# Regrouping the visual-norm matmuls with the cosine matmuls, relaxing waits at the end of the context phase, and a tighter even-slot count for the expert loop

A Trainium2 kernel in raw Bass, reviewed for correctness before it was run.

## The reference

~~~python
import numpy as np
import jax
import jax.numpy as jnp
def _softmax(x, axis=-1):
    return jax.nn.softmax(x, axis=axis)
def _gelu(x):
    return jax.nn.gelu(x, approximate=True)
def _silu(x):
    return jax.nn.silu(x)
def _sigmoid(x):
    return jax.nn.sigmoid(x)
def _layernorm(x, axis=-1, eps=1e-05):
    m = jnp.mean(x, axis=axis, keepdims=True)
    v = jnp.var(x, axis=axis, keepdims=True)
    return (x - m) / jnp.sqrt(v + eps)
def _scatter_add(tgt, idx, src, axis=0):
    return tgt.at[idx].add(src)
def _segment_sum(src, seg, n):
    return jax.ops.segment_sum(src, seg, n)
kernel_name = 'mk_perceiver_d1_seqx_r4_e1e522'
def setup_inputs(seed: int=0):
    np.random.seed(seed)
    _w = jnp.asarray
    def _rec_inputs():
        import jax
        import jax.numpy as jnp
        _rk = jax.random.key(seed)
        x = -0.0003929 + 0.9999 * jax.random.normal(jax.random.fold_in(_rk, 1), (64, 64, 256), jnp.float32)
        _lenS = 64 - jax.random.randint(jax.random.fold_in(_rk, 7), (64,), 0, max(1, 64 // 4) + 1, jnp.int32)
        _lenS2 = 256 - jax.random.randint(jax.random.fold_in(_rk, 8), (64,), 0, max(1, 256 // 4) + 1, jnp.int32)
        _ctx_768P = jax.random.normal(jax.random.fold_in(_rk, 11), (64, 16, 192), jnp.float32)
        _ctx_768c = jax.random.dirichlet(jax.random.fold_in(_rk, 511), 0.3 * jnp.ones((16,), jnp.float32), (64, 256))
        _ctx_768t = jnp.einsum('bsk,bkd->bsd', _ctx_768c, _ctx_768P)
        _ctx_768t = _ctx_768t * jax.lax.rsqrt(jnp.mean(jnp.square(_ctx_768t)) + 1e-12) * 0.953939
        ctx_768 = -7.36909e-05 + 0.999899 * (_ctx_768t + 0.3 * jax.random.normal(jax.random.fold_in(_rk, 611), (64, 256, 192), jnp.float32))
        return (x, ctx_768)
    x, ctx_768 = _rec_inputs()
    def _L0_xattn_setup():
        import jax, jax.numpy as jnp
        import numpy as np
        EPS = 1e-08
        key = jax.random.key(seed)
        kv, kt, k1, k2, k3, k4 = jax.random.split(key, 6)
        B, S = (16, 256)
        VD, TD, H = (256, 192, 128)
        visual_features = jax.random.normal(kv, (B, S, VD), dtype=jnp.float32)
        text_features = jax.random.normal(kt, (B, S, TD), dtype=jnp.float32)
        Wv = jax.random.normal(k1, (H, VD), dtype=jnp.float32) * (1.0 / np.sqrt(VD))
        bv = jax.random.normal(k2, (H,), dtype=jnp.float32) * 0.01
        Wt = jax.random.normal(k3, (H, TD), dtype=jnp.float32) * (1.0 / np.sqrt(TD))
        bt = jax.random.normal(k4, (H,), dtype=jnp.float32) * 0.01
        return {'visual_features': visual_features, 'text_features': text_features, 'Wv': Wv, 'bv': bv, 'Wt': Wt, 'bt': bt}
    _L0_xattn_all = _L0_xattn_setup()
    _L0_xattn_in = {k: v for k, v in _L0_xattn_all.items() if k in ('Wv', 'bv', 'Wt', 'bt')}
    del _L0_xattn_all
    def _L0_attn_setup():
        import jax, jax.numpy as jnp
        import numpy as np
        D_MODEL = 256
        NUM_HEADS = 16
        HEAD_DIM = D_MODEL // NUM_HEADS
        B, S = (2, 512)
        EPS = 1e-08
        key = jax.random.key(seed)
        ks = jax.random.split(key, 9)
        sc = 1.0 / np.sqrt(D_MODEL)
        return {'x': jax.random.normal(ks[0], (B, S, D_MODEL), jnp.float32), 'wq': jax.random.normal(ks[1], (D_MODEL, D_MODEL), jnp.float32) * sc, 'bq': jax.random.normal(ks[2], (D_MODEL,), jnp.float32) * 0.01, 'wk': jax.random.normal(ks[3], (D_MODEL, D_MODEL), jnp.float32) * sc, 'bk': jax.random.normal(ks[4], (D_MODEL,), jnp.float32) * 0.01, 'wv': jax.random.normal(ks[5], (D_MODEL, D_MODEL), jnp.float32) * sc, 'bv': jax.random.normal(ks[6], (D_MODEL,), jnp.float32) * 0.01, 'wo': jax.random.normal(ks[7], (D_MODEL, D_MODEL), jnp.float32) * sc, 'bo': jax.random.normal(ks[8], (D_MODEL,), jnp.float32) * 0.01}
    _L0_attn_all = _L0_attn_setup()
    _L0_attn_in = {k: v for k, v in _L0_attn_all.items() if k in ('wq', 'bq', 'wk', 'bk', 'wv', 'bv', 'wo', 'bo')}
    del _L0_attn_all
    def _L0_ffn_setup():
        import jax, jax.numpy as jnp
        import numpy as np
        B, S, D, E, F = (2, 512, 256, 14, 512)
        key = jax.random.key(seed)
        k = jax.random.split(key, 4)
        h = jax.random.normal(k[0], (B, S, D), dtype=jnp.float32)
        router_w = jax.random.normal(k[1], (D, E), dtype=jnp.float32) * 0.02
        w1 = jax.random.uniform(k[2], (E, D, F), dtype=jnp.float32, minval=-1.0, maxval=1.0) * float(np.sqrt(6.0 / D))
        w2 = jax.random.uniform(k[3], (E, F, D), dtype=jnp.float32, minval=-1.0, maxval=1.0) * float(np.sqrt(6.0 / F))
        b1 = jnp.zeros((E, F), dtype=jnp.float32)
        b2 = jnp.zeros((E, D), dtype=jnp.float32)
        return {'h': h, 'router_w': router_w, 'w1': w1, 'b1': b1, 'w2': w2, 'b2': b2}
    _L0_ffn_all = _L0_ffn_setup()
    _L0_ffn_in = {k: v for k, v in _L0_ffn_all.items() if k in ('router_w', 'w1', 'b1', 'w2', 'b2')}
    del _L0_ffn_all
    return {'x': x, 'ctx_768': ctx_768, 'L0_xattn_Wv': _L0_xattn_in['Wv'], 'L0_xattn_bv': _L0_xattn_in['bv'], 'L0_xattn_Wt': _L0_xattn_in['Wt'], 'L0_xattn_bt': _L0_xattn_in['bt'], 'L0_attn_wq': _L0_attn_in['wq'], 'L0_attn_bq': _L0_attn_in['bq'], 'L0_attn_wk': _L0_attn_in['wk'], 'L0_attn_bk': _L0_attn_in['bk'], 'L0_attn_wv': _L0_attn_in['wv'], 'L0_attn_bv': _L0_attn_in['bv'], 'L0_attn_wo': _L0_attn_in['wo'], 'L0_attn_bo': _L0_attn_in['bo'], 'L0_ffn_router_w': _L0_ffn_in['router_w'], 'L0_ffn_w1': _L0_ffn_in['w1'], 'L0_ffn_b1': _L0_ffn_in['b1'], 'L0_ffn_w2': _L0_ffn_in['w2'], 'L0_ffn_b2': _L0_ffn_in['b2']}
def reference(x, ctx_768, L0_xattn_Wv, L0_xattn_bv, L0_xattn_Wt, L0_xattn_bt, L0_attn_wq, L0_attn_bq, L0_attn_wk, L0_attn_bk, L0_attn_wv, L0_attn_bv, L0_attn_wo, L0_attn_bo, L0_ffn_router_w, L0_ffn_w1, L0_ffn_b1, L0_ffn_w2, L0_ffn_b2):
    import jax
    import jax.numpy as jnp
    def _L0_xattn_ref(visual_features, text_features, Wv, bv, Wt, bt):
        import jax, jax.numpy as jnp
        import numpy as np
        EPS = 1e-08
        v = jnp.einsum('bsd,hd->bsh', visual_features, Wv) + bv
        t = jnp.einsum('bsd,hd->bsh', text_features, Wt) + bt
        dots = jnp.einsum('bih,bjh->bij', v, t)
        vn = jnp.linalg.norm(v, axis=-1)
        tn = jnp.linalg.norm(t, axis=-1)
        denom = jnp.maximum(vn[:, :, None] * tn[:, None, :], EPS)
        return dots / denom
    def _L0_attn_ref(x, wq, bq, wk, bk, wv, bv, wo, bo):
        import jax, jax.numpy as jnp
        import numpy as np
        D_MODEL = 256
        NUM_HEADS = 16
        HEAD_DIM = D_MODEL // NUM_HEADS
        B, S = (2, 512)
        EPS = 1e-08
        b, s, d = x.shape
        h, hd = (NUM_HEADS, HEAD_DIM)
        def proj(w, bias):
            return (jnp.einsum('bsd,ed->bse', x, w) + bias).reshape(b, s, h, hd).transpose(0, 2, 1, 3)
        q = proj(wq, bq)
        k = proj(wk, bk)
        v = proj(wv, bv)
        scores = jnp.einsum('bhqd,bhkd->bhqk', q, k) / np.sqrt(hd)
        attn = jax.nn.softmax(scores, axis=-1)
        o = jnp.einsum('bhqk,bhkd->bhqd', attn, v)
        v_norm_sq = jnp.sum(v * v, axis=-1, keepdims=True)
        align = jnp.sum(o * v, axis=-1, keepdims=True) / (v_norm_sq + EPS)
        o = o - align * v
        o = o.transpose(0, 2, 1, 3).reshape(b, s, d)
        return jnp.einsum('bsd,ed->bse', o, wo) + bo
    def _L0_ffn_ref(h, router_w, w1, b1, w2, b2):
        import jax, jax.numpy as jnp
        import numpy as np
        B, S, D, E, F = (2, 512, 256, 14, 512)
        Bb, Ss, Dd = h.shape
        x = h.reshape(-1, Dd)
        logits = x @ router_w
        assignments = jnp.argmax(logits, axis=-1)
        probs = jax.nn.softmax(logits, axis=-1)
        weights = jnp.take_along_axis(probs, assignments[:, None], axis=1)[:, 0]
        hid = jnp.einsum('nd,edf->nef', x, w1) + b1
        hid = jax.nn.gelu(hid, approximate=False)
        all_out = jnp.einsum('nef,efd->ned', hid, w2) + b2
        sel = jnp.take_along_axis(all_out, assignments[:, None, None], axis=1)[:, 0, :]
        moe_out = (sel * weights[:, None]).reshape(Bb, Ss, Dd)
        return moe_out
    x = x + _L0_xattn_ref(_layernorm(x, axis=-1), ctx_768, L0_xattn_Wv, L0_xattn_bv, L0_xattn_Wt, L0_xattn_bt)
    x = x + _L0_attn_ref(_layernorm(x, axis=-1), L0_attn_wq, L0_attn_bq, L0_attn_wk, L0_attn_bk, L0_attn_wv, L0_attn_bv, L0_attn_wo, L0_attn_bo)
    x = x + _L0_ffn_ref(_layernorm(x, axis=-1), L0_ffn_router_w, L0_ffn_w1, L0_ffn_b1, L0_ffn_w2, L0_ffn_b2)
    return x
_drawn_inputs = setup_inputs
def setup_inputs(seed=0):
    import zlib
    import numpy as np
    out = dict(_drawn_inputs(seed))
    spreads = {'L0_ffn_b1': (0.0, 0.68), 'L0_ffn_b2': (0.0, 0.676)}
    factors = {'L0_xattn_bv': 21.271,
     'L0_xattn_bt': 46.176,
     'L0_attn_bq': 8.0,
     'L0_attn_bk': 64.0,
     'L0_attn_bv': 3.406,
     'L0_attn_bo': 2.911}
    for name, (base, spread) in spreads.items():
        noise = np.random.default_rng([zlib.crc32(name.encode()), seed]).standard_normal(out[name].shape)
        drawn = base * np.exp(spread * noise) if base else spread * noise
        out[name] = jnp.asarray(drawn.astype(out[name].dtype))
    for name, factor in factors.items():
        out[name] = (out[name] * factor).astype(out[name].dtype)
    return out
~~~

## The kernel before

This version passed the check below.

Parts that the change does not touch are left out, as marked.

~~~python
from contextlib import ExitStack
import numpy as np
import concourse.bass as bass
from concourse import mybir
F32 = mybir.dt.float32
BF16 = mybir.dt.bfloat16
U32 = mybir.dt.uint32
I32 = mybir.dt.int32
ALU = mybir.AluOpType
ACT = mybir.ActivationFunctionType
AX = mybir.AxisListType
P = 128
B, S, D = 64, 64, 256
SC, DC, H = 256, 192, 128
NH, HD = 16, 16
E, F = 14, 512
NTOK = B * S
NT = NTOK // P
CB = DC - P
NB = NT // 2
CW = 4 * SC + 2 * SC
KC = D // P
FC = F // P
HC = P // HD
NPAIR = NH // 2
RG = P // 2
HG = RG // HD
VW = 2 * (HD + 1)
W2N = 16
W2C = E * FC * D // W2N
NSLOT = NTOK // P + E - 1
EVEN = -(-(NTOK // P + E // 2) // 4) * 4
REGION = NTOK + P
PAD0 = 8
REC = 264
R_RSTD, R_MEAN, R_VAR, R_PROB, R_TOK = D, D + 1, D + 2, D + 3, D + 4
NOWHERE = 1 << 20
LN_EPS, ATT_EPS, COS_EPS = 1e-5, 1e-8, 1e-8
ZEROED, CONSTS = 4, 12
TURNED = 4
AHEAD = 6
LO, HI = 8, 28
RING, RLO, RHI = 8, 12, 28
RESTS = 12
TURN = 4
GROUP = 4
DX = D + E
HEADT = 24
HEAD = -(-(HEADT * P - E * (P - 1)) // P)
LOOSE = 7
RECS = 8
LOG_SCALE = 2.0 ** -10
def need(engine, semaphore, value, most=None):
    if isinstance(value, int):
        if value <= 0:
            return
        if most is not None:
            value = min(value, most)
    engine.wait_ge(semaphore, value)
def run_steps(engine, step, first, last, lo=LO, hi=HI, turn=TURN):
    for i in range(first, lo):
        step(i, i % turn)
    with engine.Fori(0, (hi - lo) // turn) as n:
        for k in range(turn):
            step(n * turn + (lo + k), (lo + k) % turn)
    for i in range(hi, last):
        step(i, i % turn)
def live(t):
    return not isinstance(t, int) or 0 <= t < NT
def paired(t):
    return not isinstance(t, int) or 0 <= t < NB
def run_slots(engine, step, first, last, used_tab, begin=0):
    run_steps(engine, lambda i, k: step(i, k, (0, EVEN)), begin, EVEN + last, HEAD + 1, EVEN - 4, RECS)
    used = engine.value_load(used_tab[0:1, 0:1], min_val=0, max_val=NSLOT)
    with engine.If(used > EVEN):
        for i in range(EVEN + first, NSLOT + last):
            step(i, i % RECS, (EVEN, NSLOT))
def within(t, part):
    return not isinstance(t, int) or part[0] <= t < part[1]
def arrivals(t, slot, ring, each):
    if isinstance(t, int):
        return each * (t // ring + 1)
    return (t - slot) * (each // ring) + each
def context_arrivals(t, slot):
    if isinstance(t, int):
        return 16 + 32 * (t // 4)
    return (t - slot) * 8 + 16
def build(nc, x, xT, ctxT, wvT, wtT, xb, wqT, wkT, avT, woT, bq, bk, bv, bo, boc, woN, routerT, w1, w2, b1T, b2, out):
    routed = nc.dram_tensor("routed", ((E + 1) * REGION, REC), F32).ap()
    deviations = nc.dram_tensor("deviations", (NB, P, 2), F32).ap()
    ctx = ExitStack()
    with ctx:
        def sb(name, shape, dtype=F32):
            return ctx.enter_context(nc.sbuf_tensor(name, shape, dtype))
        def sem(name):
            return ctx.enter_context(nc.semaphore(name))
# ... lines 97 to 127 left out
        ident = sb("ident", [P, P])
        ones = sb("ones", [P, P])
        ones16 = sb("ones16", [P, P], BF16)
        before16 = sb("before16", [P, P], BF16)
# ... lines 132 to 140 left out
        head_mask = sb("head_mask", [P, HG])
        slot_row = sb("slot_row", [P, HEAD])
        region0 = sb("region0", [P, E])
        pad_rec = sb("pad_rec", [P, REC])
        arena = sb("arena", [P, 10560])
        vT, vsq = (arena[:, 4096 + n * 2 * D:4096 + (n + 1) * 2 * D].rearrange("p (s j) -> p s j", s=2) for n in range(2))
        std_b = arena[:, 2048:2048 + 4 * P].rearrange("p (s j) -> p s j", s=2)
        wvc_s = arena[:, 2048 + 4 * P:2048 + 4 * P + KC * H].rearrange("p (c h) -> p c h", c=KC)
# ... lines 149 to 160 left out
        b2_s = tok[:, 0:E * D]
        slot_rec = sb("slot_rec", [P, RECS, REC])
        pair_stats = sb("pair_stats", [P, 2, 2, 6])
        pair_mv = sb("pair_mv", [P, 2, 2, 2])
# ... lines 165 to 227 left out
        psum = ctx.enter_context(nc.psum_tensor("psum", [P, 8 * 512], F32))
# ... lines 229 to 361 left out
        def _(pool):
# ... lines 363 to 367 left out
            for tile, value in ((pair_rstd, LOG_SCALE ** 0.5), (pair_rvar, LOG_SCALE)):
                pool.memset(tile[:, 0:2 * TURNED], value).then_inc(s["vnorm_unit"], 1)
            def later_consts(i):
                if 4 <= i < 6:
# ... lines 372 to 394 left out
                elif i == 7:
                    for tile, step, base, row in ((iota_e, 1, -E, 0), (region0, REGION, -P, 0), (slot_no, 0, -HEAD, 1),
                                                  (slot_off, 0, P * HEAD, -P), (slot_row, 1, 1, 0)):
                        pool.iota(tile[:, :], [[step, tile.shape[1]]], base=base, channel_multiplier=row,
                                  allow_small_or_imprecise_dtypes=True).then_inc(s["consts_made"], 1)
                    pool.wait_ge(s["zeroed"], ZEROED)
                    pool.iota(pad_rec[:, R_TOK:R_TOK + 1].bitcast(U32), [[0, 1]], base=NOWHERE, channel_multiplier=0)\
                        .then_inc(s["consts_made"], 1)
            def context_step(j, k):
                p, q = k % 2, k % 2
                def deviation(n, p):
# ... lines 406 to 416 left out
                    pool.tensor_tensor(pair_std[:, pair], pair_vareps[:, p], pair_rstd[:, pair], ALU.mult)\
                        .then_inc(s["a_std"], 1)
                n = j + TURNED
                if isinstance(j, int) and 0 <= n < TURNED:
# ... lines 421 to 452 left out
            def attention_step(i, k):
# ... lines 454 to 471 left out
                if live(i):
                    need(pool, s["xn_ok"], i + 1)
                    pool.tensor_tensor(rows(i), rows(i), bo_s[:, :], ALU.add).then_inc(s["bo_added"], 1)
                if not isinstance(x, int):
                    settled(x, (k - 9) % RING)
                if live(y):
# ... lines 478 to 482 left out
                if live(w) and k % GROUP == GROUP - 1:
                    r = slice((k - 7) % RING, (k - 7) % RING + GROUP)
                    need(pool, s["stats3_ok"], w + 1)
                    pool.tensor_tensor(vareps3[:, :], rec[:, r, R_VAR], eps[:, :].broadcast_to([P, GROUP]), ALU.add)\
# ... lines 487 to 499 left out
                return send
            run_steps(pool, context_step, -4, NB - 1, 6, 10)
            pool.wait_ge(s["consts_in"], 16 * RESTS)
            pool.wait_ge(s["consts_made"], CONSTS)
# ... lines 504 to 506 left out
            context_step(NB, NB)
            run_steps(pool, attention_step, 2, NT + 2, RLO, RHI, RING)
            def expert_step(i, k, part):
                t, n, r, q = i + 1, (k + 1) % RECS, (k + 1) % 4, k % 4
                if within(i, part):
                    need(pool, s["g_y"], i + 1)
                    need(pool, s["g_token"], i + 1)
                if within(t, part):
                    need(pool, rec_in[n], arrivals(t, n, RECS, 16))
                    if not isinstance(t, int) or t >= 4:
                        need(pool, y_out[r], arrivals(t - 4, r, 4, 16))
                    pool.tensor_tensor(token_of[:, r, :], slot_rec[:, n, R_TOK:R_TOK + 1].bitcast(U32), zero_u[:, :],
                                       ALU.add).then_inc(s["g_token"], 1)
                if not within(i, part):
                    return
                if isinstance(i, int) and i == HEAD:
                    for n in range(HEAD - 3, HEAD):
                        pool.wait_ge(y_out[n % 4], arrivals(n, n % 4, 4, 16))
                pool.indirect_dma_start(
                    out=out, out_offset=bass.IndirectOffsetOnAxis(ap=token_of[:, q, :], axis=0),
                    in_=yout[:, q, :], in_offset=None, bounds_check=NTOK - 1, oob_is_err=False).then_inc(y_out[q], 16)
            def slot_step(i):
                expert_step(i, i % RECS, (0, EVEN))
            slot_step(-1)
            send = attention_step(NT + 2, 2)
# ... lines 532 to 545 left out
        def _(dve):
# ... lines 547 to 554 left out
            def context_step(j, k):
# ... lines 556 to 577 left out
                if opening:
                    if paired(t):
                        normalise()
                    raw_statistics(j + TURNED, k, q)
                    statistics(j + TURNED, q)
                if isinstance(j, int) and j == 0:
                    normalise()
                    for n in (TURNED, TURNED + 1):
                        raw_statistics(n, n % 4, n % 2)
                        statistics(n, n % 2)
                if isinstance(j, int) and j == -3:
                    dve.wait_ge(s["csum_psum"], 1)
                    dve.scalar_tensor_tensor(wvc_s[:, :, :], bank(2, H).unsqueeze(1).broadcast_to([P, KC, H]), -1.0 / D,
                                             wv_s[:, :, :], ALU.mult, ALU.add).then_inc(s["centre_ok"], 1)
                if paired(v) and not (isinstance(v, int) and v < TURNED):
                    need(dve, s["v_psum"], v + 1)
                    need(dve, s["dots_psum"], v - 1)
                    need(dve, std_in[p], arrivals(v - TURNED, p, 2, 16))
                    if isinstance(v, int) and v == TURNED:
                        dve.wait_ge(s["first_made"], 6)
                    dve.scalar_tensor_tensor(vT[:, p, :].rearrange("f (h t) -> f h t", h=2),
                                             std_b[:, p, :].rearrange("f (t h) -> f h t", h=2), xbs_s[:, :],
                                             bank(p, 2 * P).rearrange("f (h t) -> f h t", h=2), ALU.mult, ALU.add)\
                        .then_inc(s["v_sbuf"], 1)
                def norm_of_v(j, q, column):
                    need(dve, s["vnorm_psum"], j + 1)
                    need(dve, s["norms_kept"], j - 1)
                    dve.tensor_tensor(vnorm[:, q, :], bank(column)[:, 2 * P:2 * P + 2], pair_rvar[:, bass.ds(j * 2, 2)],
                                      ALU.mult).then_inc(s["vnorm_sbuf"], 1)
                if paired(j) and not (isinstance(j, int) and j < TURNED):
                    need(dve, s["a_std"], j - TURNED + 1)
                    norm_of_v(j, q, q)
                if paired(b):
                    need(dve, s["tok_sum"], b + 1)
                    for h in range(2):
                        raw = dve.bn_stats(stats[:, h, :], rows(b * 2 + h))
                    raw.then_inc(s["stats_raw"], 1)
                    need(dve, s["stats_raw"], b + 1)
                    need(dve, s["std_ok"], b - 1)
                    for h in range(2):
                        whole = dve.bn_aggr(mv[:, p, h, :], stats[:, h, :])
                    whole.then_inc(s["stats_ok"], 1)
                if paired(j):
                    need(dve, s["dots_psum"], j + 1)
                    need(dve, s["norms_log"], j - 1)
                    need(dve, s["vnorm_sbuf"], j + 1)
                    for h in range(2):
                        kept = dve.tensor_scalar(norm[:, q, h * SC:(h + 1) * SC], bank(2)[:, h * SC:(h + 1) * SC],
                                                 vnorm[:, q, h:h + 1], LOG_SCALE * COS_EPS ** 2, ALU.mult, ALU.max)
                    kept.then_inc(s["norms_kept"], 1)
                if paired(v) and isinstance(v, int) and v < TURNED:
                    if v == 0:
                        dve.wait_ge(s["vnorm_unit"], 2)
                    norm_of_v(v, p, 1)
                if isinstance(j, int) and j == 1:
                    raw_statistics(AHEAD, AHEAD % 4, AHEAD % 2)
                    statistics(AHEAD, AHEAD % 2)
                if paired(j + AHEAD) and not (isinstance(j, int) and j < 1):
                    raw_statistics(j + AHEAD, (k + AHEAD) % 4, (k + AHEAD) % 2)
                    statistics(j + AHEAD, (k + AHEAD) % 2)
                if isinstance(v, int) and v == NB - 3:
# ... lines 639 to 645 left out
                if isinstance(v, int) and v == NB - 2:
# ... lines 647 to 649 left out
                    dve.wait_ge(s["fold_ok"], 2)
                if paired(j):
                    need(dve, s["norms_inv"], j + 1)
                    need(dve, s["tok_sum"], j - 1)
                    for h in range(2):
                        c = slice(h * SC, (h + 1) * SC)
                        made = dve.scalar_tensor_tensor(cos[:, q, c], rnorm[:, q, c], pair_rstd[:, bass.ds(j * 2 + h, 1)],
                                                        bank(3)[:, c], ALU.mult, ALU.mult)
# ... lines 658 to 660 left out
            def attention_step(i, k, parts=("tile", "ranked", "lcs", "sums", "late"), aside=()):
                t, u, y, w, z = i + 1, i - 1, i - 3, i - 4, i - 5
                if "tile" not in parts:
                    u = y = w = NT
                r = (k - 4) % RING
# ... lines 666 to 672 left out
                first = (k - k % GROUP) % RING
                done = slice(first, first + GROUP)
                of_group = i - 3
                of_last = i - 4 - k % GROUP
                o_ps = bank(7, NH * (HD + 1)).rearrange("p (h d) -> p h d", h=NH)
                rank_ps = bank(7)[:, 400:400 + GROUP * E].rearrange("p (t e) -> p t e", t=GROUP)
                def each(column):
                    return column.unsqueeze(2).broadcast_to([P, GROUP, E])
                experts = iota_e[:, :].unsqueeze(1).broadcast_to([P, GROUP, E])
                def normalise(t, p):
# ... lines 683 to 690 left out
                if live(y):
                    need(dve, s["rsum_ok"], y + 1)
                    dve.tensor_tensor(o_n[:, :].rearrange("p (h d) -> p h d", h=NH), o_ps[:, :, 0:HD],
                                      rsum[:, :].unsqueeze(2).broadcast_to([P, NH, HD]), ALU.mult)\
                        .then_inc(s["on_ok"], 1)
                if live(t) and not (isinstance(t, int) and t in (1, 2)):
                    normalise(t, (k + 1) % 2)
                if isinstance(i, int) and i == 0:
# ... lines 699 to 703 left out
                if live(w):
                    need(dve, s["wo_psum"], w + 1)
                    need(dve, s["bo_added"], w + 1)
                    if not isinstance(w, int) or w >= RING:
                        need(dve, rec_out[r], arrivals(w - RING, r, RING, 16))
                    dve.tensor_tensor(rec[:, r, 0:D], bank(6, D), rows(w), ALU.add).then_inc(s["x3_ok"], 1)
# ... lines 710 to 855 left out
            def head_tables():
# ... lines 857 to 859 left out
                settle()
                dve.tensor_copy(expert_tab[:, 0:HEAD], expert_head[:, :]).then_inc(s["head_ok"], 1)
                plan(dve.tensor_reduce(base_head[:, :], risen_head[:, :, :], AX.X, ALU.add))
                settle()
                plan(dve.scalar_tensor_tensor(base_head[:, :], slot_row[0:1, :], float(P), base_head[:, :],
                                              ALU.mult, ALU.add))
                settle()
                dve.tensor_copy(base_tab[:, 0:HEAD], base_head[:, :]).then_inc(s["head_ok"], 1)
            def plan_counts():
                dve.wait_ge(s["count_psum"], 1)
# ... lines 870 to 901 left out
            def plan_tables():
                dve.wait_ge(s["rows_psum"], 1)
                dve.tensor_copy(expert_tab[:, HEAD:], bank(7)[0:1, HEAD:NSLOT]).then_inc(s["plan_ok"], 1)
                dve.tensor_copy(base_tab[:, HEAD:], bank(7)[0:1, P + HEAD:P + NSLOT]).then_inc(s["plan_ok"], 1)
            def normalise_slot(t, r):
                need(dve, rec_in[r], arrivals(t, r, RECS, 16))
# ... lines 908 to 965 left out
        def _(act):
# ... lines 967 to 973 left out
            def context_step(i, k):
# ... lines 975 to 981 left out
                if paired(t):
                    need(act, s["vnorm_psum"], t - 1)
                    if isinstance(t, int) and t < TURNED:
                        need(act, s["v_psum"], t + 1)
                        need(act, s["dots_psum"], t - 1)
                        act.activation(vT[:, p, :], bank(1, 2 * P), ACT.Identity, bias=xbv_s).then_inc(s["v_sbuf"], 1)
                        act.activation(vsq[:, p, :], bank(1, 2 * P), ACT.Square, bias=xbv_s).then_inc(s["vsq_ok"], 1)
                    else:
                        need(act, s["v_sbuf"], t + 1)
                        act.activation(vsq[:, p, :], vT[:, p, :], ACT.Square).then_inc(s["vsq_ok"], 1)
                if paired(n) and isinstance(n, int) and n < TURNED:
                    need(act, s["a_xT_psum"], n + 1)
# ... lines 994 to 1028 left out
            def attention_step(i, k):
                p, t, u, v, y, z = k % 2, i + 1, i - 1, i - 2, i - 3, i - 5
                if live(i):
                    need(act, s["qk_psum"], i + 1)
                    for c in range(KC):
                        last = act.activation(kT[:, p, c * P:(c + 1) * P], bank(4)[:, c * P:(c + 1) * P],
                                              ACT.Identity, bias=bk_s[:, c:c + 1])
                    last.then_inc(s["k_ok"], 1)
                if live(i):
                    need(act, s["s_psum"], i - 1)
                    for c in range(KC):
                        last = act.activation(qT[:, p, c * P:(c + 1) * P], bank(4)[:, (KC + c) * P:(KC + c + 1) * P],
                                              ACT.Identity, bias=bq_s[:, c:c + 1])
                    last.then_inc(s["q_ok"], 1)
                if live(v):
                    copy_probabilities(v, p)
                if live(z) and k % GROUP == 0:
                    route_exponents(z)
                def spread_keys(places):
                    for g in places:
                        last = act.activation(kd[:, p, :, :, g * S:(g + 1) * S],
                                              kT[:, p, :].rearrange("p (c b j) -> p c b j", c=KC, b=2), ACT.Copy,
                                              scale=head_mask[:, g:g + 1])
                    return last
                if live(i):
                    need(act, s["k_ok"], i + 1)
# ... lines 1055 to 1067 left out
                if live(u):
                    spread_second_values((k - 1) % 2, (k - 1) % 4)
            run_steps(act, context_step, -1, NB, 4, 12)
            context_step(NB, NB)
            act.wait_ge(s["consts_in"], 16 * RESTS)
# ... lines 1073 to 1075 left out
            context_step(NB + 1, NB + 1)
            run_steps(act, attention_step, 1, NT, RLO)
            def copy_slot(t, q):
                need(act, s["g_xT_psum"], t + 1)
                need(act, s["g_hT_psum"], t - 1)
                act.activation(xgT[:, q, :], turn_bank(t), ACT.Copy).then_inc(s["g_xT"], 1)
            def gelu_slot(i, p, e):
                need(act, s["g_hT_psum"], i + 1)
                need(act, s["g_y_psum"], i - 1)
                for f in range(FC):
                    last = act.activation(hidT[:, p, f * P:(f + 1) * P], hid_bank(p)[:, f * P:(f + 1) * P], ACT.Gelu,
                                          bias=b1_s[:, bass.ds(e * FC + f, 1)])
                last.then_inc(s["g_hT"], 1)
            def expert_of(i):
                return act.value_load(expert_tab[0:1, bass.ds(i, 1)], min_val=0, max_val=E - 1)
# ... lines 1091 to 1119 left out
            def expert_step(i, k, part):
                t = i + 1
                if isinstance(i, int) and i == HEAD:
                    act.wait_ge(s["plan_ok"], 3)
                if within(i, part):
# ... lines 1125 to 1130 left out
        @block.tensor
        def _(pe):
            pe.wait_ge(s["first_made"], 5)
            for n in range(11):
                pe.matmul(bank(7, P), ident[:, :], ones[:, :], start=True, stop=True)
            pe.wait_ge(s["wv_in"], 16)
            for c in range(KC):
                mm = pe.matmul(bank(2, H), ones[:, :], wv_s[:, c, :], start=c == 0, stop=c == KC - 1)
            mm.then_inc(s["csum_psum"], 1)
            def turn(tile, source, signal):
                for c in range(KC):
                    mm = pe.transpose(tile[:, c * P:(c + 1) * P], source[:, c * P:(c + 1) * P], ident[:, :])
                mm.then_inc(signal, 1)
            def context_step(i, k):
                t, p, n, u, q = i, k % 2, i + 1, i - 1, (k - 1) % 2
                def norm_of_v(v, r, column):
                    need(pe, s["vsq_ok"], v + 1)
                    for j in range(2):
                        mm = pe.matmul(bank(column)[:, 2 * P + j:2 * P + j + 1], vsq[:, r, j * P:(j + 1) * P], ones[:, 0:1],
                                       start=True, stop=True)
                    mm.then_inc(s["vnorm_psum"], 1)
                if paired(t):
                    if isinstance(i, int) and i == 0:
                        pe.wait_ge(s["wt_in"], 16)
                        pe.wait_ge(s["ctx_head_in"], 16)
                    else:
                        need(pe, ctx_in[k], context_arrivals(t, k))
                    need(pe, s["t_sbuf"], t - 1)
                    pe.matmul(t_bank(p, 0), wt_s[:, 0, :], ctx_in_sb[:, k, 0:2 * SC], start=True, stop=False)
                    if isinstance(i, int) and i == 0:
                        pe.wait_ge(ctx_in[0], 16)
                    pe.matmul(t_bank(p, 1), wt_s[:, 0, :], ctx_in_sb[:, k, 2 * SC:4 * SC], start=True, stop=False)
                    if isinstance(i, int) and i == 0:
                        pe.wait_ge(s["wv_in"], 16)
                    raw = not (isinstance(t, int) and t < TURNED)
                    if raw:
                        need(pe, s["vnorm_sbuf"], t - 1)
                        if isinstance(t, int) and t == TURNED:
                            pe.wait_ge(s["a_xT"], TURNED)
                    else:
                        need(pe, s["a_xT"], t + 1)
                        need(pe, s["vnorm_sbuf"], t)
                    need(pe, s["v_sbuf"], t)
                    if isinstance(t, int) and t == NB - 2:
                        pe.wait_ge(s["bor_ok"], 1)
                    if isinstance(t, int) and t == NB - 1:
                        pe.wait_ge(s["fold_ok"], 2)
                    for c in range(KC):
                        if raw:
                            mm = pe.matmul(bank(p, 2 * P), wvc_s[:, c, :], xT_s[:, k, c * 2 * P:(c + 1) * 2 * P],
                                           start=c == 0, stop=c == KC - 1)
                        else:
                            mm = pe.matmul(bank(1, 2 * P), wv_s[:, c, :], pair_xnT[:, p, c * 2 * P:(c + 1) * 2 * P],
                                           start=c == 0, stop=c == KC - 1)
                    mm.then_inc(s["v_psum"], 1)
                if isinstance(n, int) and 0 <= n < TURNED:
                    need(pe, s["a_xn"], n + 1)
                    need(pe, s["a_xT"], n)
                    for c in range(KC):
                        for h in range(2):
                            mm = pe.transpose(bank(0)[:, (2 * c + h) * P:(2 * c + h + 1) * P],
                                              pair_xn[:, q, h * D + c * P:h * D + (c + 1) * P], ident[:, :])
                    mm.then_inc(s["a_xT_psum"], 1)
                if paired(u) and not (isinstance(u, int) and u < TURNED):
                    norm_of_v(u, q, q)
                if isinstance(n, int) and n == NB:
                    pe.wait_ge(s["t_sbuf"], NB - 1)
                    attention_step(-1, 3)
                if paired(t):
                    for b in range(2):
                        r = slice(b * CB, (b + 1) * CB)
                        mm = pe.matmul(t_bank(p, b), wt_s[r, 1, :], ctx_in_sb[r, k, 4 * SC:CW], start=False, stop=True)
                    mm.then_inc(s["t_psum"], 1)
                if paired(u):
                    need(pe, s["t_sbuf"], u + 1)
                    need(pe, s["cos_sbuf"], u)
                    if isinstance(u, int) and u == 0:
                        pe.wait_ge(s["centre_ok"], 1)
                    for b in range(2):
                        h = slice(b * S, (b + 1) * S)
                        pe.matmul(bank(2)[h, :], ones[:, h], tsq[:, q, b * 2 * SC:(b + 1) * 2 * SC], start=True, stop=True)
                    for j in range(2):
                        for b in range(2):
                            h = slice(b * S, (b + 1) * S)
                            mm = pe.matmul(bank(3)[h, j * SC:(j + 1) * SC], vT[:, q, j * P + b * S:j * P + (b + 1) * S],
                                           tT[:, q, (2 * b + j) * SC:(2 * b + j + 1) * SC], start=True, stop=True)
                    mm.then_inc(s["dots_psum"], 1)
                if paired(t) and isinstance(t, int) and t < TURNED:
                    norm_of_v(t, p, 1)
                if isinstance(t, int) and t == NB - 3:
                    pe.wait_ge(s["consts_in"], 16 * RESTS)
                    pe.wait_ge(s["v_sbuf"], t + 1)
                    for a in range(KC):
                        mm = pe.matmul(fold[:, 0, :], ones[:, :], rt_s[:, a, :], start=a == 0, stop=a == KC - 1)
                    mm.then_inc(s["csum_psum"], 1)
                if isinstance(t, int) and t == NB - 2:
                    pe.wait_ge(s["vnorm_sbuf"], t)
                    for d in range(KC):
                        for a in range(KC):
                            pe.matmul(fold[:, 1 + d, :], woN_s[:, a, d * P:(d + 1) * P], av_s[:, a, D:DX], start=a == 0,
                                      stop=a == KC - 1)
                    for a in range(KC):
                        mm = pe.matmul(fold[:, 3, :], ones[:, :], bor_s[:, a, :], start=a == 0, stop=a == KC - 1)
                    mm.then_inc(s["fold_psum"], 1)
            def turn_probabilities(v, p):
                need(pe, s["exp_ok"], v + 1)
                need(pe, s["pT_ok"], v)
                for n in range(NPAIR):
                    mm = pe.transpose(psum[:, 1024 + n * P:1024 + (n + 1) * P], prob[:, p, n * P:(n + 1) * P],
                                      ident[:, :])
                mm.then_inc(s["pT_psum"], 1)
            def turn_output(y, q):
                need(pe, s["of_ok"], y + 1)
                turn(bank(5), o_f[:, q, :], s["oT_psum"])
            def rank_group(last):
                rank_ps = bank(7)[:, 400:400 + GROUP * E].rearrange("p (t e) -> p t e", t=GROUP)
                need(pe, s["ranked_ok"], last - 3)
                need(pe, s["earlier_ok"], last - 3)
                need(pe, s["onehot_ok"], last + 1)
                pe.matmul(rank_ps, before16[:, :], onehot[:, :, :], start=True, stop=False)
                pe.matmul(rank_ps, ones16[:, :], earlier[:, :].unsqueeze(1).broadcast_to([P, GROUP, E]),
                          start=False, stop=False)
# ... lines 1253 to 1256 left out
            def count_experts(tiles, signal):
                pe.wait_ge(s["earlier_ok"], tiles)
                pe.matmul(bank(7)[:, 384:384 + E], ones16[:, :], earlier[:, :], start=True, stop=True).then_inc(signal, 1)
            def weigh_values(v, p):
                need(pe, s["pT_ok"], v + 1)
                need(pe, s["vd_ok"], v + 1)
                need(pe, s["on_ok"], v)
                for n in range(NPAIR):
                    for b in range(2):
                        h = slice(b * S, (b + 1) * S)
                        mm = pe.matmul(bank(7)[h, n * VW:(n + 1) * VW], probT[:, p, n * P + b * S:n * P + (b + 1) * S],
                                       vd[:, p, b, n, :], start=True, stop=True)
                mm.then_inc(s["o_psum"], 1)
            def project(y, q):
# ... lines 1271 to 1276 left out
            def attention_step(i, k):
                p, t, u, v, y, w = k % 2, i + 1, i - 1, i - 2, i - 3, i - 4
                def scores(c):
                    q = (k - 1) % 2
                    for b in range(2):
                        h = slice(b * S, (b + 1) * S)
                        for g in range(2):
                            r = slice(g * RG, (g + 1) * RG)
                            mm = pe.matmul(bank(g)[h, c * HG * S:(c + 1) * HG * S],
                                           qT[r, q, c * P + b * S:c * P + (b + 1) * S], kd[r, q, c, b, :],
                                           start=True, stop=True)
                    return mm
                def before_scores():
                    if live(u):
                        q = (k - 1) % 2
                        need(pe, s["q_ok"], u + 1)
                        need(pe, s["kd_ok"], u + 1)
                        need(pe, s["centred"], u)
                def all_scores():
                    if live(u):
                        scores(0)
                        scores(1).then_inc(s["s_psum"], 1)
                def project_tile(weight, m):
                    for c in range(KC):
                        at = (m * KC + c) * P
                        for d in range(KC):
                            mm = pe.matmul(bank(4)[:, at:at + P], weight[:, d, c * P:(c + 1) * P],
                                           xnT[:, p, d * P:(d + 1) * P], start=d == 0, stop=d == KC - 1)
                    return mm
                if isinstance(i, int) and i == NT:
                    before_scores()
                    all_scores()
                    need(pe, s["l1_ok"], i)
                    project(w, p)
                    return
                ramp = isinstance(i, int) and i < 3
                if live(i):
# ... lines 1314 to 1321 left out
                before_scores()
                if live(v) and not ramp:
                    turn_probabilities(v, p)
                if live(i):
# ... lines 1326 to 1340 left out
                all_scores()
                if live(w) and k % GROUP == GROUP - 1:
                    need(pe, s["on_ok"], v)
                    rank_group(w)
                if isinstance(i, int) and i == HEADT + 4:
                    need(pe, s["on_ok"], v)
                    count_experts(HEADT, s["head_psum"])
                if live(v):
                    if k % GROUP == 0:
                        need(pe, s["ranked_ok"], i - 4)
                    weigh_values(v, p)
                if live(y):
                    need(pe, s["xT_ok"], i + 2, NT)
                    turn_output(y, (k - 3) % 2)
            run_steps(pe, context_step, -1, NB, 8, 12)
            pe.wait_ge(s["consts_made"], CONSTS)
            attention_step(0, 0)
            context_step(NB, NB)
            pe.wait_ge(s["vnorm_sbuf"], NB)
            attention_step(1, 1)
            pe.wait_ge(s["cos_sbuf"], NB)
            run_steps(pe, attention_step, 2, NT + 1)
            def expert_of(u):
                return pe.value_load(expert_tab[0:1, bass.ds(u, 1)], min_val=0, max_val=E - 1)
            def first_layer(i, r):
                p = r % 2
                need(pe, s["g_xT"], i + 1)
                need(pe, s["g_hT"], i - 1)
                need(pe, w1_in[r], arrivals(i, r, 4, 16))
                for f in range(FC):
                    for c in range(KC):
                        mm = pe.matmul(hid_bank(p)[:, f * P:(f + 1) * P], w1_s[:, r, c * F + f * P:c * F + (f + 1) * P],
                                       xgT[:, p, c * P:(c + 1) * P], start=c == 0, stop=c == KC - 1)
                mm.then_inc(s["g_hT_psum"], 1)
            def turn_slot(t, q):
                need(pe, s["g_xg"], t + 1)
                need(pe, s["g_xT"], t)
# ... lines 1378 to 1433 left out
            pe.wait_ge(s["columns_ok"], 1)
            for n, column in enumerate((slot_e, slot_b)):
                mm = pe.transpose(bank(7)[0:1, n * P:n * P + NSLOT], column[:, :], ident[0:NSLOT, 0:NSLOT])
            mm.then_inc(s["rows_psum"], 1)
            def expert_step(i, k, part):
                t, u = i + 1, i - 1
                if isinstance(i, int) and i == HEAD:
                    pe.wait_ge(s["plan_ok"], 3)
                if within(u, part):
# ... lines 1443 to 1458 left out
def lay_out(x, ctx_768, L0_xattn_Wv, L0_xattn_bv, L0_xattn_Wt, L0_xattn_bt, L0_attn_wq, L0_attn_bq, L0_attn_wk,
# ... lines 1460 to 1465 left out
    return {
        "x": np.ascontiguousarray(x.reshape(NTOK, D)),
        "xT": np.ascontiguousarray(x.reshape(NB, 2 * P, KC, P).transpose(0, 3, 2, 1).reshape(NB, P, KC * 2 * P)),
        "ctxT": np.concatenate([ctx[..., :P].transpose(0, 4, 2, 1, 3).reshape(NB, P, 4 * SC),
# ... lines 1470 to 1489 left out
def kernel(**inputs):
# ... lines 1491 to 1494 left out
    args = {n: nc.dram_tensor(n, a.shape, F32, kind="ExternalInput").ap() for n, a in arrays.items()}
    args["out"] = nc.dram_tensor("out", (NTOK, D), F32, kind="ExternalOutput").ap()
# ... lines 1497 to 1500 left out
~~~

## The change

The squared-norm matmuls of v are split into two 64-row halves and moved next to the norm and dot matmuls, which already use that half-array shape. The vector engine reads the result one stage later, after the token statistics, so that it does not stall on it. Two PE waits on `vnorm_sbuf` near the end of the context phase are dropped or moved to the first scores, where the banks are really reused. The unconditional expert slots shrink from 40 to 39, with `LOOPED` keeping the rolled part a whole number of ring turns.

~~~diff
--- before.py
+++ after.py
@@ -28,9 +28,9 @@
 VW = 2 * (HD + 1)
 W2N = 16
 W2C = E * FC * D // W2N
 NSLOT = NTOK // P + E - 1
-EVEN = -(-(NTOK // P + E // 2) // 4) * 4
+EVEN = NTOK // P + E // 2
 REGION = NTOK + P
 PAD0 = 8
 REC = 264
 R_RSTD, R_MEAN, R_VAR, R_PROB, R_TOK = D, D + 1, D + 2, D + 3, D + 4
@@ -48,8 +48,9 @@
 HEADT = 24
 HEAD = -(-(HEADT * P - E * (P - 1)) // P)
 LOOSE = 7
 RECS = 8
+LOOPED = HEAD + 1 + (EVEN - HEAD - 2) // RECS * RECS
 LOG_SCALE = 2.0 ** -10
 def need(engine, semaphore, value, most=None):
     if isinstance(value, int):
         if value <= 0:
@@ -69,9 +70,9 @@
     return not isinstance(t, int) or 0 <= t < NT
 def paired(t):
     return not isinstance(t, int) or 0 <= t < NB
 def run_slots(engine, step, first, last, used_tab, begin=0):
-    run_steps(engine, lambda i, k: step(i, k, (0, EVEN)), begin, EVEN + last, HEAD + 1, EVEN - 4, RECS)
+    run_steps(engine, lambda i, k: step(i, k, (0, EVEN)), begin, EVEN + last, HEAD + 1, LOOPED, RECS)
     used = engine.value_load(used_tab[0:1, 0:1], min_val=0, max_val=NSLOT)
     with engine.If(used > EVEN):
         for i in range(EVEN + first, NSLOT + last):
             step(i, i % RECS, (EVEN, NSLOT))
@@ -603,11 +604,8 @@
                     need(dve, s["vnorm_psum"], j + 1)
                     need(dve, s["norms_kept"], j - 1)
                     dve.tensor_tensor(vnorm[:, q, :], bank(column)[:, 2 * P:2 * P + 2], pair_rvar[:, bass.ds(j * 2, 2)],
                                       ALU.mult).then_inc(s["vnorm_sbuf"], 1)
-                if paired(j) and not (isinstance(j, int) and j < TURNED):
-                    need(dve, s["a_std"], j - TURNED + 1)
-                    norm_of_v(j, q, q)
                 if paired(b):
                     need(dve, s["tok_sum"], b + 1)
                     for h in range(2):
                         raw = dve.bn_stats(stats[:, h, :], rows(b * 2 + h))
@@ -616,8 +614,11 @@
                     need(dve, s["std_ok"], b - 1)
                     for h in range(2):
                         whole = dve.bn_aggr(mv[:, p, h, :], stats[:, h, :])
                     whole.then_inc(s["stats_ok"], 1)
+                if paired(j) and not (isinstance(j, int) and j < TURNED):
+                    need(dve, s["a_std"], j - TURNED + 1)
+                    norm_of_v(j, q, q)
                 if paired(j):
                     need(dve, s["dots_psum"], j + 1)
                     need(dve, s["norms_log"], j - 1)
                     need(dve, s["vnorm_sbuf"], j + 1)
@@ -1145,10 +1146,12 @@
                 t, p, n, u, q = i, k % 2, i + 1, i - 1, (k - 1) % 2
                 def norm_of_v(v, r, column):
                     need(pe, s["vsq_ok"], v + 1)
                     for j in range(2):
-                        mm = pe.matmul(bank(column)[:, 2 * P + j:2 * P + j + 1], vsq[:, r, j * P:(j + 1) * P], ones[:, 0:1],
-                                       start=True, stop=True)
+                        for b in range(2):
+                            h = slice(b * S, (b + 1) * S)
+                            mm = pe.matmul(bank(column)[h, 2 * P + j:2 * P + j + 1], vsq[:, r, j * P + b * S:j * P + (b + 1) * S],
+                                           ones[:, 0:1], start=True, stop=True)
                     mm.then_inc(s["vnorm_psum"], 1)
                 if paired(t):
                     if isinstance(i, int) and i == 0:
                         pe.wait_ge(s["wt_in"], 16)
@@ -1190,10 +1193,8 @@
                         for h in range(2):
                             mm = pe.transpose(bank(0)[:, (2 * c + h) * P:(2 * c + h + 1) * P],
                                               pair_xn[:, q, h * D + c * P:h * D + (c + 1) * P], ident[:, :])
                     mm.then_inc(s["a_xT_psum"], 1)
-                if paired(u) and not (isinstance(u, int) and u < TURNED):
-                    norm_of_v(u, q, q)
                 if isinstance(n, int) and n == NB:
                     pe.wait_ge(s["t_sbuf"], NB - 1)
                     attention_step(-1, 3)
                 if paired(t):
@@ -1205,8 +1206,10 @@
                     need(pe, s["t_sbuf"], u + 1)
                     need(pe, s["cos_sbuf"], u)
                     if isinstance(u, int) and u == 0:
                         pe.wait_ge(s["centre_ok"], 1)
+                    if not (isinstance(u, int) and u < TURNED):
+                        norm_of_v(u, q, q)
                     for b in range(2):
                         h = slice(b * S, (b + 1) * S)
                         pe.matmul(bank(2)[h, :], ones[:, h], tsq[:, q, b * 2 * SC:(b + 1) * 2 * SC], start=True, stop=True)
                     for j in range(2):
@@ -1223,9 +1226,8 @@
                     for a in range(KC):
                         mm = pe.matmul(fold[:, 0, :], ones[:, :], rt_s[:, a, :], start=a == 0, stop=a == KC - 1)
                     mm.then_inc(s["csum_psum"], 1)
                 if isinstance(t, int) and t == NB - 2:
-                    pe.wait_ge(s["vnorm_sbuf"], t)
                     for d in range(KC):
                         for a in range(KC):
                             pe.matmul(fold[:, 1 + d, :], woN_s[:, a, d * P:(d + 1) * P], av_s[:, a, D:DX], start=a == 0,
                                       stop=a == KC - 1)
@@ -1291,8 +1293,10 @@
                         q = (k - 1) % 2
                         need(pe, s["q_ok"], u + 1)
                         need(pe, s["kd_ok"], u + 1)
                         need(pe, s["centred"], u)
+                    if isinstance(u, int) and u == 0:
+                        pe.wait_ge(s["vnorm_sbuf"], NB)
                 def all_scores():
                     if live(u):
                         scores(0)
                         scores(1).then_inc(s["s_psum"], 1)
@@ -1355,9 +1359,8 @@
             run_steps(pe, context_step, -1, NB, 8, 12)
             pe.wait_ge(s["consts_made"], CONSTS)
             attention_step(0, 0)
             context_step(NB, NB)
-            pe.wait_ge(s["vnorm_sbuf"], NB)
             attention_step(1, 1)
             pe.wait_ge(s["cos_sbuf"], NB)
             run_steps(pe, attention_step, 2, NT + 1)
             def expert_of(u):
~~~

## The check

The check is the build for the chip, then a run in the instruction-level simulator with its race detector on. The run must end, and the outputs must be finite and agree with the reference within bounds. The ways it can end:

A. it passes
B. a data race: two accesses to the same memory (SBUF, PSUM or DRAM) that nothing orders, a PSUM bank conflict among them
C. a semaphore race: a wait that different increments can meet, or an increment or clear that is not ordered with a wait and can change what the wait sees
D. deadlock or hang: instructions wait on each other for ever, whether the build finds the cycle, the simulator stops, or the run times out
E. NaN or inf turns up in an output or on the way
F. wrong values: finite, but they differ from the reference by more than the check allows
G. a read of memory that was never written or still holds another tile's data, or an access out of bounds
H. the build refuses the kernel: no space, an operand or instruction that the hardware rules do not allow, or a check of the builder such as low-precision accumulation
I. the chip stops the program with an error

## The review, before the run

Several offsets sit in omitted lines. Below, the vector engine's `v` is taken as j+1 and `b` as j-1, from the parities of `p` and `q`.

**Slot loop.** NT=32, E=14, HEAD=11, NSLOT=45. `EVEN` goes from 40 to 39, and `LOOPED` = 12 + 26//8*8 = 36, so the rolled part is still 12..35, three turns of 8. Static tails use `i % RECS` and `within`. A rolled step at i=35 can look three slots ahead before leaving (0, 39), and the visible look-ahead is one. Ring counts follow the absolute slot number, so an odd boundary does not shift them. If 40 slots are used, the conditional part now runs where it did not before.

**Split norm matmul.** Rows `h` of column 2P+j receive the sum over `vsq[:, r, j*P + b*S : ...+S]`. These are the same values as before, in the half-row form that the dots use. Each matmul is its own start/stop group, and the increment stays on the last one. Safe.

**Deadlock.** PE norm(u) now also waits for `t_sbuf` u+1 and `cos_sbuf` u.
- ACT vsq(t) waits for norm(t-2). It already depended on dots(t-2) through vT(t), and dots(t-2) has the same two waits, so no new edge appears.
- Vector norm(j) is followed at once by a wait for `dots_psum` j+1 in the same PE step. The statistics now placed before it need `tok_sum` of b=j-1, their own `stats_raw` and the older `std_ok` b-1.
- `attention_step(-1, 3)` now precedes norm(14). It already preceded dots(14), and only the statistics lay between the vector engine's norm and its dots wait. No cycle found.

**Steady-state bank reuse.** norm(u) sits in bank(q). The next writer of that bank is v(u+2), guarded by `need(pe, s["vnorm_sbuf"], t - 1)`, which then demands u+1 counts. Safe.

**Moved final wait.** Scores fill banks 0 and 1. `before_scores` now holds `pe.wait_ge(s["vnorm_sbuf"], NB)` for u=0, ahead of the first score matmul. Visible projection work in attention step 1 uses bank 4. Safe as far as shown.

**Removed wait at t == NB-2: least trust.** The definition of `fold` is omitted, but its guards locate it.
- Its first write at t=13 waits for `v_sbuf` 14, which means v(13) has been read out of bank 1.
- v(15), the next v in bank 1, waits for `fold_ok` 2.
- Bank 0 does not fit: v(14) may still be being read there when the t=14 fold is written. Banks 2 and 3 and the t banks do not match these waits either.

So `fold` almost certainly shares bank 1.

At PE step 14, u=13 and q=1, so `norm_of_v(u, q, q)` writes `bank(1)[:, 256:258]` and raises `vnorm_psum` to 14. PE then runs dots(13), which contains no further wait, and goes straight to `pe.matmul(fold[:, 1 + d, :], ...)` in bank 1.

Meanwhile the vector engine, in step 13, reads `bank(column)[:, 2 * P:2 * P + 2]` from bank 1 and only then raises `vnorm_sbuf` to 14. The deleted `pe.wait_ge(s["vnorm_sbuf"], t)` with t=14 was exactly the edge from that read to the fold writes. The remaining waits reach only `vnorm_sbuf` 13, `cos_sbuf` 13 and `bor_ok` 1, and all of these precede the read. The time spent in dots(13) may hide the overlap, but it orders nothing.

The Trainium skill's page "PSUM — Partial Sum Buffer" makes engines exclusive per bank and 32-partition quadrant, even at disjoint columns. The kernel respects that rule elsewhere: `weigh_values` waits for `ranked_ok`, although the rank columns are disjoint from its own.

The edit also delays both the norm write and its read, which narrows the time margin.

**Numerics and uninitialised reads.** The formulas are unchanged, and every norm column is written before `vnorm_psum` rises.

The main doubts are the hidden placement of `fold` and whether the detector works by bank.

Chances: A 0.25, B 0.60, C 0.02, D 0.05, E 0.01, F 0.03, G 0.02, H 0.01, I 0.01.
Forecast: B.

## The result

The version failed with a data race.

~~~text
PsumBankConflict: PSUM bank conflict (core 0): DVE READ(psum) and the earlier PE WRITE(psum) both use PSUM bank 1, partitions 0-31, and nothing orders them: the earlier instruction is PE instruction #267 and engine DVE is only synchronized with PE instructions through #255. Two engines may not access one 2048-byte PSUM bank within the same 32-partition quadrant at the same time, reads included and whether or not their bytes overlap (here partitions 0-127 on PE and 0-127 on DVE): the bank is one single-ported RAM per partition and the hardware does not arbitrate. On trn2 the NEFF runs to completion and NRT reports TRAINIUM_NC_ERROR_TYPE_PSUM_COLLISION (NRT_EXEC_COMPLETED_WITH_ERR, code 1004), a colliding read can return corrupted data and a colliding Activation or DVE write is mostly dropped; measured for every pairing of a PE write, an Activation read or write and a DVE read or write in one block, clean across quadrants and across banks. Order the two with a semaphore wait, or put them on different banks. (neuron-cc's scheduler fences such pairs, in a pass concourse does not run; Tile serializes the accesses to each PSUM bank.)
Prior Instruction I-7464 :  PE Matmult out=[dt.float32@psum_set+954:[[4096, 128], [1, 14]]] in=[dt.float32@bor_s_set+14:[[28, 128], [1, 14]], dt.float32@ones_set:[[128, 128], [1, 128]]] start_tensor_calc=False stop_tensor_calc=True tile_size=(128, 128) tile_position=(0, 0)  update:S[fold_psum]++1
Current Instruction I-2873 : DVE TensorTensor wait:S[norms_kept]>=12 out=[dt.float32@vnorm_set+2:[[4, 128], [1, 2]]] in=[dt.float32@psum_set+768:[[4096, 128], [1, 2]], dt.float32@arena_set+3130:[[10560, 128], [1, 2]]] op=AluOpType.mult  update:S[vnorm_sbuf]++1
~~~

## The repair

A later version passed the same check. Against the failing version:

~~~diff
--- before.py
+++ after.py
@@ -1188,18 +1188,26 @@
                     mm.then_inc(s["v_psum"], 1)
                 if isinstance(n, int) and 0 <= n < TURNED:
                     need(pe, s["a_xn"], n + 1)
                     need(pe, s["a_xT"], n)
                     for c in range(KC):
                         for h in range(2):
                             mm = pe.transpose(bank(0)[:, (2 * c + h) * P:(2 * c + h + 1) * P],
                                               pair_xn[:, q, h * D + c * P:h * D + (c + 1) * P], ident[:, :])
                     mm.then_inc(s["a_xT_psum"], 1)
+                if isinstance(t, int) and t == NB - 2:
+                    for d in range(KC):
+                        for a in range(KC):
+                            pe.matmul(fold[:, 1 + d, :], woN_s[:, a, d * P:(d + 1) * P], av_s[:, a, D:DX], start=a == 0,
+                                      stop=a == KC - 1)
+                    for a in range(KC):
+                        mm = pe.matmul(fold[:, 3, :], ones[:, :], bor_s[:, a, :], start=a == 0, stop=a == KC - 1)
+                    mm.then_inc(s["fold_psum"], 1)
                 if isinstance(n, int) and n == NB:
                     pe.wait_ge(s["t_sbuf"], NB - 1)
                     attention_step(-1, 3)
                 if paired(t):
                     for b in range(2):
                         r = slice(b * CB, (b + 1) * CB)
                         mm = pe.matmul(t_bank(p, b), wt_s[r, 1, :], ctx_in_sb[r, k, 4 * SC:CW], start=False, stop=True)
                     mm.then_inc(s["t_psum"], 1)
                 if paired(u):
@@ -1220,26 +1228,18 @@
                     mm.then_inc(s["dots_psum"], 1)
                 if paired(t) and isinstance(t, int) and t < TURNED:
                     norm_of_v(t, p, 1)
                 if isinstance(t, int) and t == NB - 3:
                     pe.wait_ge(s["consts_in"], 16 * RESTS)
                     pe.wait_ge(s["v_sbuf"], t + 1)
                     for a in range(KC):
                         mm = pe.matmul(fold[:, 0, :], ones[:, :], rt_s[:, a, :], start=a == 0, stop=a == KC - 1)
                     mm.then_inc(s["csum_psum"], 1)
-                if isinstance(t, int) and t == NB - 2:
-                    for d in range(KC):
-                        for a in range(KC):
-                            pe.matmul(fold[:, 1 + d, :], woN_s[:, a, d * P:(d + 1) * P], av_s[:, a, D:DX], start=a == 0,
-                                      stop=a == KC - 1)
-                    for a in range(KC):
-                        mm = pe.matmul(fold[:, 3, :], ones[:, :], bor_s[:, a, :], start=a == 0, stop=a == KC - 1)
-                    mm.then_inc(s["fold_psum"], 1)
             def turn_probabilities(v, p):
                 need(pe, s["exp_ok"], v + 1)
                 need(pe, s["pT_ok"], v)
                 for n in range(NPAIR):
                     mm = pe.transpose(psum[:, 1024 + n * P:1024 + (n + 1) * P], prob[:, p, n * P:(n + 1) * P],
                                       ident[:, :])
                 mm.then_inc(s["pT_psum"], 1)
             def turn_output(y, q):
                 need(pe, s["of_ok"], y + 1)
~~~

## Which parts matter

Each of these was run through the same check:

- only the part of the repair at lines 1197 to 1197 (from `if isinstance(n, int) and n == NB:`) of the failing version: failed with a data race, as before
- only the part of the repair at lines 1229 to 1236 (from `if isinstance(t, int) and t == NB - 2:`) of the failing version: deadlocked ("DeadlockException: Deadlock detected! / simulate(): machine quiescent with 25 timeline(s) still parked — deadlock: /   core 0 I-1597: parked on SemWait { wait: SyncWait { sync_type: semaphore, id: 169, ant_name: Some("cos_sbuf"), wait_mode: sem_ge_imm, wait_value: Some(14), wait_reg: None }, receive_overhead_ns: 35 }")

## Why

**Where the two accesses sit.** The prior instruction writes `psum_set+954`. With 512 elements per bank that is bank 1, column 442. It reads `bor_s` and raises `fold_psum`, so it is the last matmul of `fold[:, 3, :]`. Since 442 = 400 + 3·14, `fold` begins at column 400 of bank 1 if its blocks of 14 columns lie side by side (its definition is left out).

The current instruction reads `psum_set+768`, which is bank 1, column 256 = 2·P. Its wait `S[norms_kept]>=12` comes from `need(dve, s["norms_kept"], j - 1)`, so j = 13. Its output `vnorm_set+2` is the second half of `vnorm`, so q = 1. This is `norm_of_v(13, 1, 1)` on the vector engine.

**Why nothing orders them.** At t = NB-2 = 14, u is 13 and q is 1.
- `norm_of_v(u, q, q)` writes the norm into bank 1 and raises `vnorm_psum` to 14.
- Six norm-and-dot matmuls follow, with no wait between them.
- The six fold matmuls at the end of the step then write bank 1.

The vector engine's read waits for `vnorm_psum` 14, the last matmul of the norm. Six plus six matmuls lead from that one to the last fold matmul, itself included, which matches the message's #255 and #267.

In the other direction, the deleted `pe.wait_ge(s["vnorm_sbuf"], t)` asked for 14 counts, which means the read of norm 13 was over. The waits that remain in PE step 14 before the fold are, beside the one on the context load, `vnorm_sbuf` 13, `cos_sbuf` 13, `t_sbuf` 14, `v_sbuf` 14, `vsq_ok` 14 and `bor_ok` 1. None of them follows that read. So fold and read are unordered in both directions, in one bank and on all partitions. The columns are disjoint, but the rule is by bank and quadrant.

By reading, deleting the wait is enough. In the old position of `norm_of_v` no other PE wait before the fold covered the read of norm 13 either (not run).

**What the repair does.** It moves the t = NB-2 fold block from after the dots to before `norm_of_v(13)`. The order is now fold, norm 13, then the vector read behind `vnorm_psum` 14, so that one signal covers the fold as well.

The waits of the same step's v matmuls guard the earlier position. `v_sbuf` 14 means v 13 has been read out of bank 1, and `vnorm_sbuf` 13 means norms up to 12 have been read. The next v in bank 1, at t = 15, waits for `vnorm_sbuf` 14 and `fold_ok` 2. This is a cure by program order, with no new wait.

**The runs of parts.**
- The insertion alone leaves the late block in place. That block still follows norm 13 unordered, and the race remains.
- The deletion alone takes away every printed raise of `fold_psum`, and the run deadlocks with `cos_sbuf` 14 wanted. On the vector engine, `dve.wait_ge(s["fold_ok"], 2)` stands in code order before the `made = dve.scalar_tensor_tensor(cos[...]` of the same step. If `fold_ok` depends on `fold_psum`, in lines left out, the vector engine stops there and cos 13 is never made. The message does not name the engine that waits for `cos_sbuf`. It need not be PE, whose own wait for 14 at t = 15 comes after its `fold_ok` wait.

Both halves are needed because they are one move.

Restoring the deleted wait before the late block is a smaller repair that the code supports (not run).

**Not involved.** The repair leaves `EVEN` and `LOOPED`, the two-half norm matmuls, the `vnorm_sbuf` NB wait moved into `before_scores`, and the vector engine's later norm as they were, and the version passes.

**Not settled.** The readers of `fold` are in lines left out. What keeps them clear of the PE's norm 13 write after the repair is known only from the passing run.

## On a chip

Yes, it could do harm. The page "PSUM — Partial Sum Buffer" of the Trainium skill reports that a PE write and a vector read in the same bank and quadrant at once raise an error with status 1004, even at disjoint columns, and that colliding readers mostly get wrong data. Whether the two would coincide on a given run depends on timing that nothing shown fixes.

## The review in hindsight

The review was right in letter and in cause. The deciding step was to place `fold` without its definition. It tested each bank against the surviving guards, found that `v_sbuf` 14 at t = 13 and `fold_ok` 2 before v 15 fit only bank 1, and then took the deleted wait at t = 14 as "exactly the edge from that read to the fold writes". The address `psum_set+954` confirms the bank, and `norms_kept>=12` confirms norm 13. It also named the remaining waits as `vnorm_sbuf` 13, `cos_sbuf` 13 and `bor_ok` 1 and stated that each precedes the read. It left out `t_sbuf` 14, `v_sbuf` 14 and `vsq_ok` 14, none of which follows the read either.

One hedged remark was not borne out in this run. "The time spent in dots(13) may hide the overlap" allows for the read coming first. The message calls the fold write the earlier access. The conclusion did not rest on that remark, since the review added that the time "orders nothing".

## What to carry to other kernels

When a wait is deleted, name the read it stood for, and look for another wait that reaches the same count for that same trip; a count one lower covers the trips up to the one before, not this one. Look at the whole PSUM bank, because small results parked in spare columns can conflict with another engine's use of the bank even when no bytes overlap. Sometimes the order can be had without a wait: issue the extra writes on the same engine before the write whose signal the reader already waits for, once earlier readers of the bank are known to be done. Then check also that the readers of the extra writes are ordered against that later write, which is in the same bank.
